# A change to a kernel

A Trainium2 kernel in raw Bass. Each change is traced through the code before it is run; then its result is given, and at the end why.

## The inputs

From the reference program:

~~~python
kernel_name = 'mk_gnn_preln_d2_gnn_r64_a2e471'
~~~

The reference program's inputs, by name, type and shape:

~~~text
x: float32 [100000, 128]
src: int32 [50000]
dst: int32 [50000]
edge_attr_20: float32 [50000, 20]
edge_weight: float32 [50000]
L0_gnn_W_l: float32 [128, 128]
L0_gnn_b_l: float32 [128]
L0_gnn_W_r: float32 [128, 128]
L0_gnn_b_r: float32 [128]
L0_gnn_att: float32 [4, 32]
L0_gnn_bias: float32 [128]
L1_gnn_W_in2f: float32 [128, 128]
L1_gnn_Wf1: float32 [20, 128]
L1_gnn_bf1: float32 [128]
L1_gnn_Wf2: float32 [128, 128]
L1_gnn_bf2: float32 [128]
L1_gnn_Wo1: float32 [128, 128]
L1_gnn_bo1: float32 [128]
L1_gnn_Wo2: float32 [128, 128]
L1_gnn_bo2: float32 [128]
~~~

## The kernel

This version passes the check below. Parts that the changes do not touch are left out, as marked.

~~~python
from contextlib import ExitStack
import concourse.bass as bass
from concourse import mybir
P = 128
F = 128
HEADS = 4
HC = F // HEADS
TILES = 4
C = TILES * P
J = 16
GROUP = J * P
QUADS = J // 4
J_ACT = J - 2
DST_ACT = 0
RX = 4
RN = 2
EPS = 1e-5
SLOPE = 0.2
SKIP = 1 << 20
EARLY = (1, 1)
ALU = mybir.AluOpType
ACT = mybir.ActivationFunctionType
F32 = mybir.dt.float32
BF16 = mybir.dt.bfloat16
I32 = mybir.dt.int32
def turn(k, u):
    return k + u // 2 + 1
def gnn(nc, x, src, dst, edge_attr, edge_weight, W_l, b_l, W_r, b_r, att, bias,
        W_in, Wf1, bf1, Wf2, bf2, Wo1, bo1, Wo2, bo2, out):
    N = x.shape[0]
    E = src.shape[0]
    RBF = edge_attr.shape[1]
    NC = -(-E // C)
    NC += NC % 2
    NG = -(-N // GROUP)
    FULL = E // C
    REST = E - FULL * C
    assert NG == NC // 2
    assert REST and NC == FULL + 1 and NC <= P and NC >= 6 and NG >= 4
    x1_dram = nc.dram_tensor("x1_dram", (N, F), F32).ap()
    x1_end_dram = nc.dram_tensor("x1_end_dram", (NC, P, TILES * F), F32).ap()
    sum_dram = nc.dram_tensor("sum_dram", (N + C, F), F32).ap()
    goes_dram = nc.dram_tensor("goes_dram", (NC, C), BF16).ap()
    src_dram = nc.dram_tensor("src_dram", (NC, C), F32).ap()
    keep_dram = nc.dram_tensor("keep_dram", (NC, C), BF16).ap()
    weight_dram = nc.dram_tensor("weight_dram", (NC, C), F32).ap()
    attr_dram = nc.dram_tensor("attr_dram", (NC * C, RBF), F32).ap()
    with ExitStack() as ctx:
        def sb(name, shape, dt=F32):
            return ctx.enter_context(nc.sbuf_tensor(name, shape, dt))
        def two(name, shape, dt=F32):
            return [sb(f"{name}{i}", shape, dt) for i in range(2)]
        def sem(name):
            return ctx.enter_context(nc.semaphore(name))
        def sems(name, n=2):
            return [sem(f"{name}{i}") for i in range(n)]
        bank = [ctx.enter_context(nc.psum_tensor(f"bank{i}", [P, 512], F32)) for i in range(8)]
# ... lines 58 to 75 left out
        ones3 = sb("ones3", [3, 512], BF16)
        index = sb("index", [P, 12 * NC], I32)
        columns = sb("columns", [P, 8 * NC])
        dump = sb("dump", [P, TILES])
# ... lines 80 to 83 left out
        def ring(name, n):
            return [sb(f"{name}{i}", [P, J * F]) for i in range(n)]
# ... lines 86 to 89 left out
        with ExitStack() as place:
            def at(name, shape, dt=F32):
                return place.enter_context(nc.sbuf_tensor(name, shape, dt))
# ... lines 93 to 101 left out
            def at2(name, shape, dt=F32):
                return [at(f"{name}{i}", shape, dt) for i in range(2)]
# ... lines 104 to 131 left out
        a_xd = two("a_xd", [P, TILES * F])
        a_ns = sb("a_ns", [P, TILES * F])
        a_nd = sb("a_nd", [P, TILES * F])
# ... lines 135 to 160 left out
        def stat(name, n, rings):
            return [{"six": sb(f"{name}_six{i}", [P, n, 6]),
                     "sum": sb(f"{name}_sum{i}", [P, n]),
                     "dif": sb(f"{name}_dif{i}", [P, n]),
                     "sq": sb(f"{name}_sq{i}", [P, n]),
                     "sq2": sb(f"{name}_sq2{i}", [P, n]),
                     "var": sb(f"{name}_var{i}", [P, n]),
                     "log": sb(f"{name}_log{i}", [P, n]),
                     "rstd": sb(f"{name}_rstd{i}", [P, n]),
                     "shift": sb(f"{name}_shift{i}", [P, n])}
                    for i in range(rings)]
        stat_d = stat("stat_d", J, 2)
        stat_e = stat("stat_e", 2 * TILES, 2)
        gidx = [sb(f"gidx{i}", [P, 8], I32) for i in range(2)]
        sidx = [sb(f"sidx{i}", [P, 4], I32) for i in range(2)]
# ... lines 176 to 221 left out
        N_CONST = 17
        N_RAW = 9
        in_slot = [len(range(i, NG, RN)) for i in range(RN)]
        HALF = NC // 2
        bound = N - 1
        ROUNDS = (NG - 1 - RX) // RX
        def early(s):
            return EARLY[s] * F
        def late(s):
            return 16 * (TILES - EARLY[1 - s])
        def node_rows(a, g):
            start = g * GROUP if not isinstance(g, int) or g < NG - 1 else N - GROUP
            return a[bass.ds(start, GROUP), :].rearrange("(p j) f -> p (j f)", p=P)
        block = ctx.enter_context(nc.Block())
        @block.sync
        def _(sp):
            def const(tile, a):
                sp.dma_start(tile, a).then_inc(load_const, 16)
# ... lines 240 to 252 left out
            def by_chunk(i, r0, r1, a):
                sp.dma_start(raw[r0:r1, i, :], a.rearrange("(r c) -> r c", c=C)).then_inc(load_raw, 16)
            def part(i, r, c0, a):
                sp.dma_start(raw[r:r + 1, i, c0:c0 + a.shape[0]], a.rearrange("(o c) -> o c", o=1)).then_inc(load_raw, 16)
# ... lines 257 to 281 left out
            def load(g, slot):
                sp.dma_start(d_x[slot][:, :], node_rows(x, g)).then_inc(xd_loaded[slot], 16)
            def store(g, slot):
                sp.wait_ge(d_x1_ready, QUADS * g + QUADS)
                sp.dma_start(node_rows(x1_dram, g), d_x1[slot % RN][:, :]).then_inc(x1_stored[slot % RN], 16)
            with sp.Fori(0, ROUNDS) as m:
                for i in range(RX):
                    store(m * RX + i, i)
                    load(m * RX + i + RX, i)
            for g in range(ROUNDS * RX, NG):
                if g == NG - 1:
                    sp.wait_ge(x1_stored[(g - 1) % RN], 16 * in_slot[(g - 1) % RN])
                store(g, g % RX)
                if g + RX < NG:
                    load(g + RX, g % RX)
            sp.wait_ge(store_setup, 96)
            sp.wait_ge(index_ready, 3)
            sum_flat = sum_dram.rearrange("n f -> (n f)")
            def clear(k):
                if isinstance(k, int) and k == NG - 1:
                    sp.dma_start(sum_flat[k * GROUP * F:(N + C) * F].rearrange("(p m) -> p m", p=P), zero[:, :]).then_inc(cleared, 16)
                else:
                    sp.dma_start(sum_flat[bass.ds(k * GROUP * F, GROUP * F)].rearrange("(p m) -> p m", p=P),
                                 zero[:, 0:J * F]).then_inc(cleared, 16)
            def load_gidx(k, u):
                s = u % 2
                sp.dma_start(gidx[s][:, :], index[:, bass.ds(12 * (2 * k + u), 8)]).then_inc(gidx_loaded[s], 16)
            def step_a(k, u, t0, gather=True, keep=True, end=True):
                s = u % 2
                if gather:
                    sp.wait_ge(src_gathered[s], 64 * turn(k, u))
                    sp.wait_ge(dst_gathered[s], 64 * turn(k, u))
                    load_gidx(k, u + 2)
                if keep:
                    if t0 >= 2:
                        sp.wait_ge(sum_scan, 2 * k + u - 1)
                    sp.dma_start(a_keep[s][:, :], keep_dram[bass.ds(2 * k + u, 1), :].broadcast_to([P, C])).then_inc(keep_loaded[s], 16)
                if end and t0 >= 3:
                    if t0 >= 5:
                        sp.wait_ge(early_scattered[1 - s], 16 * EARLY[1 - s] * turn(k, u - 5))
                        sp.sem_inc(sync_step, 1)
                    sp.dma_start(sidx[1 - s][:, :], index[:, bass.ds(12 * (2 * k + u - 3) + 8, 4)]).then_inc(sidx_ld[1 - s], 16)
                    sp.wait_ge(x1_ready, 2 * k + u - 2)
                    sp.dma_start(x1_end_dram[bass.ds(2 * k + u - 3, 1), :, :].rearrange("o p f -> (o p) f"),
                                 a_x1[1 - s][:, :]).then_inc(end_stored[1 - s], 16)
            load_gidx(0, 0)
            load_gidx(0, 1)
            for u in range(4):
                step_a(0, u, u)
                if u % 2:
                    clear(u // 2)
            with sp.Fori(2, HALF - 1) as k:
                for u in range(2):
                    step_a(k, u, 4 + u)
                clear(k)
            for u in range(5):
                step_a(HALF - 1, u, 4 + u, gather=False, keep=u < 2)
            clear(HALF - 1)
            for s in range(2):
                sp.wait_ge(end_stored[s], 16 * HALF)
                sp.wait_ge(early_scattered[s], 16 * EARLY[s] * HALF)
            sp.wait_ge(index_ready, 4)
            def load_rows_b(k, u, t0):
                s = u % 2
                t = 2 * k + u
                if t0 >= 2:
                    sp.wait_ge(b_xo_ready, t - 1)
                    sp.sem_inc(sync_step, 1)
                    sp.wait_ge(b_norm, t - 1)
                    sp.sem_inc(sync_step, 1)
                sp.dma_start(b_x[s][:, :], x1_end_dram[bass.ds(NC - 1 - t, 1), :, :].rearrange("o p f -> (o p) f")).then_inc(b_x_ld[s], 16)
                if t0 >= 2:
                    sp.wait_ge(x1_scattered[s], late(s) * turn(k, u - 2))
                    sp.sem_inc(sync_step, 1)
                sp.dma_start(sidx[s][:, :], index[:, bass.ds(12 * (NC - 1 - t) + 8, 4)]).then_inc(sidx_ld[s], 16)
                if t0 >= 2:
                    sp.wait_ge(b_fa_turned, t - 1)
                    sp.sem_inc(sync_step, 1)
                sp.dma_start(b_fa[s][:, :], attr_dram[bass.ds((NC - 1 - t) * C, C), :].rearrange("(p j) r -> p (j r)", p=P)).then_inc(b_fa_ld[s], 16)
            def step_b(k, u, t0, ahead=True):
                s = u % 2
# ... lines 363 to 365 left out
                if t0 >= 2:
                    sp.wait_ge(b_msg_ready, t - 1)
                    sp.sem_inc(sync_step, 1)
                sp.dma_start(b_goes[s][:, :], goes_dram[bass.ds(NC - 1 - t, 1), :].broadcast_to([P, C])).then_inc(b_goes_ld[s], 16)
                sp.dma_start(b_w[s][:, :], weight_dram[bass.ds(NC - 1 - t, 1), :].broadcast_to([P, C])).then_inc(b_w_ld[s], 16)
                if t0 >= 2:
                    sp.wait_ge(b_at_ready, t - 1)
                    sp.sem_inc(sync_step, 1)
                sp.dma_start(b_src[s][:, :], src_dram[bass.ds(NC - 1 - t, 1), :].broadcast_to([P, C])).then_inc(b_src_ld[s], 16)
                sp.dma_start(b_col[s][:, :], columns[:, bass.ds(8 * (NC - 1 - t), 8)]).then_inc(b_col_ld[s], 16)
            load_rows_b(0, 0, 0)
            for u in range(4):
                step_b(0, u, u)
            with sp.Fori(2, HALF - 1) as k:
                for u in range(2):
                    step_b(k, u, 4 + u)
# ... lines 382 to 385 left out
            def load_sums(g, slot):
                sp.dma_start(f_sums[slot][:, :], node_rows(sum_dram, g)).then_inc(f_sum_ld[slot], 16)
            def load_x1(g, slot):
                sp.dma_start(d_x[slot][:, :], node_rows(x1_dram, g)).then_inc(f_x1_ld[slot], 16)
            def step_f(g, slot, more=True):
                if more or g + RX < NG:
                    sp.wait_ge(f_turned, QUADS * g + QUADS)
                    load_sums(g + RX, slot)
                if more or g + RX - 1 < NG:
                    load_x1(g + RX - 1, (slot - 1) % RX)
                sp.wait_ge(f_out, QUADS * g + QUADS)
                sp.dma_start(node_rows(out, g), d_x1[slot % RN][:, :]).then_inc(out_stored[slot % RN], 16)
# ... lines 398 to 400 left out
            for g in range(RX):
                load_sums(g, g)
                if 0 < g < RX - 1:
                    load_x1(g, g)
            with sp.Fori(0, ROUNDS) as m:
                for i in range(RX):
                    step_f(m * RX + i, i)
# ... lines 408 to 414 left out
        def _(pool):
# ... lines 416 to 432 left out
            def gathers(k, u, t0):
                s = u % 2
                pool.wait_ge(gidx_loaded[s], 16 * turn(k, u))
                if t0 >= 2:
                    pool.wait_ge(norm_src, 2 * k + u - 1)
                pool.sem_inc(pool_step, 1)
                for j in range(TILES):
                    pool.indirect_dma_start(a_xs[s][:, j * F:(j + 1) * F], None, x,
                                            bass.IndirectOffsetOnAxis(ap=gidx[s][:, j:j + 1], axis=0)).then_inc(src_gathered[s], 16)
                if t0 >= 2:
                    pool.wait_ge(base_ready, 2 * k + u - 1)
                    pool.sem_inc(pool_step, 1)
                for j in range(TILES):
                    pool.indirect_dma_start(a_xd[s][:, j * F:(j + 1) * F], None, x,
                                            bass.IndirectOffsetOnAxis(ap=gidx[s][:, 4 + j:5 + j], axis=0)).then_inc(dst_gathered[s], 16)
            def early_scatters(k, u):
                s = u % 2
                pool.wait_ge(sidx_ld[s], 16 * turn(k, u))
                pool.wait_ge(early_ready, 2 * k + u + 1)
                pool.sem_inc(pool_step, 1)
                for j in range(EARLY[s]):
                    pool.indirect_dma_start(x1_dram, bass.IndirectOffsetOnAxis(ap=sidx[s][:, j:j + 1], axis=0),
                                            a_xo[s][:, j * F:(j + 1) * F], None,
                                            bounds_check=bound, oob_is_err=False).then_inc(early_scattered[s], 16)
            for i in range(RN):
                pool.wait_ge(x1_stored[i], 16 * in_slot[i])
# ... lines 459 to 467 left out
            def scatters(k, u):
                s = u % 2
                pool.wait_ge(sidx_ld[s], 16 * (turn(k, u) + HALF))
                pool.wait_ge(b_xo_ready, 2 * k + u + 1)
                pool.sem_inc(pool_step, 1)
                for j in range(EARLY[1 - s], TILES):
                    pool.indirect_dma_start(x1_dram, bass.IndirectOffsetOnAxis(ap=sidx[s][:, j:j + 1], axis=0),
                                            b_xo[s][:, j * F:(j + 1) * F], None,
                                            bounds_check=bound, oob_is_err=False).then_inc(x1_scattered[s], 16)
            def adds(k, u, first=False):
                s = u % 2
                pool.wait_ge(b_at_ready, 2 * k + u + 1)
                pool.wait_ge(b_sum_ready, 2 * k + u + 1)
                if not first:
                    pool.wait_ge(added[1 - s], 64 * turn(k, u - 1))
                pool.sem_inc(pool_step, 1)
                for j in range(TILES):
                    pool.indirect_dma_start(sum_dram, bass.IndirectOffsetOnAxis(ap=b_at[s][:, j:j + 1], axis=0),
                                            b_sum[s][:, j * F:(j + 1) * F], None, compute_op=ALU.add).then_inc(added[s], 16)
            for u in range(4):
                scatters(0, u)
# ... lines 489 to 494 left out
            for u in range(2):
                adds(HALF, u - 2)
        def statistics(dve, st, n, six_done, sumdif_done, sq_done, var_done, at, count):
            dve.wait_ge(six_done, count)
            dve.tensor_tensor(st["sum"][:, 0:n], st["six"][:, 0:n, 1], st["six"][:, 0:n, 4], ALU.add)
            dve.tensor_tensor(st["sq"][:, 0:n], st["six"][:, 0:n, 2], st["six"][:, 0:n, 5], ALU.add)
            dve.tensor_tensor(st["dif"][:, 0:n], st["six"][:, 0:n, 1], st["six"][:, 0:n, 4], ALU.subtract).then_inc(sumdif_done, 1)
            dve.wait_ge(sumdif_done, count)
            dve.scalar_tensor_tensor(out=st["sq2"][:, 0:n], in0=st["dif"][:, 0:n], scalar=F / 4.0, in1=st["dif"][:, 0:n],
                                     op0=ALU.mult, op1=ALU.mult).then_inc(sq_done, 1)
            dve.wait_ge(sq_done, count)
            dve.tensor_tensor(st["var"][:, 0:n], st["sq"][:, 0:n], st["sq2"][:, 0:n], ALU.add).then_inc(var_done, 1)
        def inverse_deviation(act, st, n, var_done, log_done, rstd_done, count):
            act.wait_ge(var_done, count)
            act.activation(st["log"][:, 0:n], st["var"][:, 0:n], ACT.Ln, scale=1.0 / F, bias=EPS).then_inc(log_done, 1)
            act.wait_ge(log_done, count)
            act.activation(st["rstd"][:, 0:n], st["log"][:, 0:n], ACT.Exp, scale=-0.5).then_inc(rstd_done, 1)
        def shifts(dve, st, n, rstd_done, shift_done, count):
            dve.wait_ge(rstd_done, count)
            dve.scalar_tensor_tensor(out=st["shift"][:, 0:n], in0=st["sum"][:, 0:n], scalar=-0.5, in1=st["rstd"][:, 0:n],
                                     op0=ALU.mult, op1=ALU.mult).then_inc(shift_done, 1)
        ONE = slice(0, 1)
        @block.vector
        def _(dve):
            n_setup = [0]
            def link(ins):
                n_setup[0] += 1
                ins.then_inc(setup, 1)
                dve.wait_ge(setup, n_setup[0])
# ... lines 524 to 529 left out
            dve.scalar_tensor_tensor(out=scatter_f[:, :], in0=goes_f[:, :], scalar=float(SKIP), in1=rawf[:, 1, :],
                                     op0=ALU.mult, op1=ALU.add).then_inc(keep_ready, 1)
            dve.tensor_copy(goes_b[:, :], goes_f[:, :]).then_inc(keep_ready, 1)
            dve.memset(ones[:, :], 1.0)
# ... lines 534 to 543 left out
            dve.tensor_scalar(att_lin[:, :], heads[:, :], cols[:, 0:1], SLOPE, ALU.mult, ALU.mult)
            dve.tensor_tensor(cols[:, 3:4], cols[:, 1:2], cols[:, 2:3], ALU.add).then_inc(weights_ready, 1)
            dve.tensor_scalar(bo1_all[:, :], ident[:, :], 0.0, cols[:, 5:6], ALU.mult, ALU.add)
            dve.tensor_scalar(cols[:, 6:7], cols[:, 5:6], -1.0, None, ALU.mult).then_inc(weights_ready, 1)
            dve.wait_ge(index_turned, 4)
            for j in range(TILES):
# ... lines 550 to 573 left out
            for j in range(TILES):
                last = dve.tensor_scalar(columns[:, :].rearrange("p (c i) -> p i c", i=8)[:, 4 + j, :],
                                         columns[:, :].rearrange("p (c i) -> p i c", i=8)[:, j, :],
                                         -1.0, dump[:, j:j + 1], ALU.mult, ALU.add)
            last.then_inc(index_ready, 1)
            def sums_d(g, slot, m, half):
                if half == 0:
                    dve.wait_ge(xd_loaded[slot], 16 * (m + 1))
                for j in range(half * J // 2, (half + 1) * J // 2):
                    last = dve.bn_stats(stat_d[slot % 2]["six"][:, j, :], d_x[slot][:, j * F:(j + 1) * F])
                if half:
                    last.then_inc(d_six, 1)
            def x1_d(g, slot, m, q):
                dve.wait_ge(d_mm, QUADS * g + q + 1)
                if q == 0 and not (isinstance(g, int) and g < RN):
                    dve.wait_ge(x1_stored[slot % RN], 16 * (RX // RN * m + slot // RN))
                dve.tensor_tensor(d_x1[slot % RN][:, q * 512:(q + 1) * 512], bank[2 + q % 2][:, :],
                                  d_x[slot][:, q * 512:(q + 1) * 512], ALU.add).then_inc(d_x1_ready, 1)
            def statistics_d(g, slot):
                if not (isinstance(g, int) and g < 2):
                    dve.wait_ge(d_norm_act, QUADS * (g - 1))
                    dve.wait_ge(d_norm_dve, g - 1)
                statistics(dve, stat_d[slot % 2], J, d_six, d_sumdif, d_sq, d_var, g, g + 1)
            def step_d(g, slot, m, front=True, back=True, back2=True, ahead=True):
# ... lines 598 to 600 left out
                if front:
                    st = stat_d[slot % 2]
                    shifts(dve, st, J, d_rstd, d_shift, g + 1)
                if back2:
                    x1_d(g - 2, *before2, 3)
                if front:
                    dve.wait_ge(d_shift, g + 1)
                    if not (isinstance(g, int) and g < RN):
                        dve.wait_ge(d_turned, QUADS * (g - 1))
                    for j in range(J_ACT, J):
                        last = dve.tensor_scalar(d_n[slot % RN][:, j * F:(j + 1) * F], d_x[slot][:, j * F:(j + 1) * F],
                                                 st["rstd"][:, j:j + 1], st["shift"][:, j:j + 1], ALU.mult, ALU.add)
                    last.then_inc(d_norm_dve, 1)
                if ahead:
# ... lines 615 to 622 left out
                    statistics_d(g + 1, after[0])
                if back:
                    x1_d(g - 1, *before, 2)
            sums_d(0, 0, 0, 0)
            sums_d(0, 0, 0, 1)
            statistics_d(0, 0)
            for g in range(RX):
                step_d(g, g, 0, back=g > 0, back2=g > 1)
            with dve.Fori(1, 1 + ROUNDS) as m:
                for i in range(RX):
                    step_d(m * RX + i, i, m)
            for g in range((1 + ROUNDS) * RX, NG + 1):
                step_d(g, g % RX, g // RX, front=g < NG, ahead=g < NG - 1)
            x1_d(NG - 1, (NG - 1) % RX, (NG - 1) // RX, 3)
            def sums_a(k, u):
                s = u % 2
                st = stat_e[s]
                dve.wait_ge(src_gathered[s], 64 * turn(k, u))
                for j in range(TILES):
                    dve.bn_stats(st["six"][:, j, :], a_xs[s][:, j * F:(j + 1) * F])
                dve.wait_ge(dst_gathered[s], 64 * turn(k, u))
                for j in range(TILES):
                    last = dve.bn_stats(st["six"][:, TILES + j, :], a_xd[s][:, j * F:(j + 1) * F])
                last.then_inc(six, 1)
            def norms_a(k, u, t0):
                s = u % 2
                t = 2 * k + u
                st = stat_e[s]
                if t0 >= 1:
                    dve.wait_ge(turned_dst, t)
                dve.wait_ge(shift, t + 1)
                for j in range(DST_ACT, TILES):
                    last = dve.tensor_scalar(a_nd[:, j * F:(j + 1) * F], a_xd[s][:, j * F:(j + 1) * F],
                                             st["rstd"][:, TILES + j:TILES + j + 1], st["shift"][:, TILES + j:TILES + j + 1],
                                             ALU.mult, ALU.add)
                last.then_inc(norm_dst, 1)
            def step_a(k, u, t0, ahead=True, front=True, mid=True, back=True):
                s = u % 2
                t = 2 * k + u
                o = 1 - s
                if mid:
                    dve.wait_ge(score_mm, t)
                    dve.wait_ge(keep_loaded[o], 16 * turn(k, u - 1))
                    if t0 == 1:
                        dve.memset(a_max[o][:, 0:1], 0.0).then_inc(max_carry, 1)
                        first = 0.0
                    else:
                        dve.tensor_copy(a_max[o][:, 0:1], a_max[s][:, C:C + 1]).then_inc(max_carry, 1)
                        first = a_max[s][:, C:C + 1]
                    dve.tensor_tensor_scan(a_max[o][:, 1:C + 1], a_keep[o][:, :], bank[5][:, :], first,
                                           ALU.mult, ALU.max).then_inc(max_scan, 1)
                    dve.wait_ge(max_carry, t)
                    dve.wait_ge(max_scan, t)
                    dve.tensor_tensor(a_d1[:, :], a_max[o][:, 0:C], a_max[o][:, 1:C + 1], ALU.subtract).then_inc(dif_decay, 1)
                    dve.tensor_tensor(a_d2[:, :], bank[5][:, :], a_max[o][:, 1:C + 1], ALU.subtract).then_inc(dif_score, 1)
                if back:
                    dve.wait_ge(out_turned, t - 1)
                    if t0 >= 4:
                        dve.wait_ge(end_stored[s], 16 * turn(k, u - 4))
                    dve.tensor_tensor(a_x1[s][:, :], bank[7][:, :], a_base[s][:, :], ALU.add).then_inc(x1_ready, 1)
                if ahead:
                    sums_a(k, u + 1)
                if back:
                    dve.wait_ge(x1_ready, t - 1)
                    if t0 >= 4:
                        dve.wait_ge(early_scattered[s], 16 * EARLY[s] * turn(k, u - 4))
                    dve.tensor_tensor(a_xo[s][:, 0:early(s)], a_x1[s][:, 0:early(s)], bo_row[:, 0:early(s)], ALU.add).then_inc(early_ready, 1)
                if front:
                    dve.wait_ge(base_mm, t + 1)
                    if back:
                        dve.wait_ge(x1_ready, t - 1)
                    dve.tensor_tensor(a_base[s][:, :], bank[6][:, :], a_xd[s][:, :], ALU.add).then_inc(base_ready, 1)
                if ahead:
                    statistics(dve, stat_e[o], 2 * TILES, six, sumdif, sq, var, t + 1, t + 2)
                if mid:
                    dve.wait_ge(exp_decay, t)
                    dve.scalar_tensor_tensor(out=a_dec[:, :], in0=a_decay[:, :], scalar=1.0, in1=a_keep[o][:, :],
                                             op0=ALU.min, op1=ALU.mult).then_inc(decay, 1)
                if ahead:
                    shifts(dve, stat_e[o], 2 * TILES, rstd, shift, t + 2)
                if mid:
                    dve.wait_ge(exp_score, t)
                    dve.wait_ge(decay, t)
                    dve.tensor_tensor_scan(a_den[o][:, :], a_dec[:, :], a_p[:, :], 0.0 if t0 == 1 else a_den[s][:, C - 1:C],
                                           ALU.mult, ALU.add).then_inc(den_scan, 1)
                    dve.tensor_tensor(a_pv[:, :], a_p[:, :], a_v[o][:, :], ALU.mult).then_inc(weighted, 1)
                    dve.wait_ge(den_scan, t)
                    dve.wait_ge(exp_self, t)
                    dve.tensor_tensor(a_all[:, :], a_den[o][:, :], a_ps[:, :], ALU.add).then_inc(den_all, 1)
                if mid:
                    dve.wait_ge(weighted, t)
                    dve.tensor_tensor_scan(a_sum[o][:, :], a_dec[:, :], a_pv[:, :], 0.0 if t0 == 1 else a_sum[s][:, C - 1:C],
                                           ALU.mult, ALU.add).then_inc(sum_scan, 1)
                if ahead:
                    norms_a(k, u + 1, t0 + 1)
                if mid:
                    dve.wait_ge(den_rec, t)
                    dve.wait_ge(sum_scan, t)
                    dve.tensor_tensor(a_o[o][:, :], a_sum[o][:, :], a_rec[:, :], ALU.mult).then_inc(att_out, 1)
            sums_a(0, 0)
            statistics(dve, stat_e[0], 2 * TILES, six, sumdif, sq, var, 0, 1)
            shifts(dve, stat_e[0], 2 * TILES, rstd, shift, 1)
            norms_a(0, 0, 0)
            for u in range(4):
                step_a(0, u, u, mid=u >= 1, back=u >= 2)
            with dve.Fori(2, HALF - 1) as k:
                for u in range(2):
                    step_a(k, u, 4 + u)
            step_a(HALF - 1, 0, 4)
            step_a(HALF - 1, 1, 5, ahead=False)
            step_a(HALF, 0, 4, ahead=False, front=False)
            step_a(HALF, 1, 5, ahead=False, front=False, mid=False)
            for s in range(2):
                dve.wait_ge(end_stored[s], 16 * HALF)
                dve.wait_ge(early_scattered[s], 16 * EARLY[s] * HALF)
            dve.memset(b_f[:, :], 1.0).then_inc(ones_set, 1)
            def sums_b(k, u, t0):
                s = u % 2
                dve.wait_ge(b_x_ld[s], 16 * turn(k, u))
                for j in range(TILES):
                    last = dve.bn_stats(stat_e[s]["six"][:, j, :], b_x[s][:, j * F:(j + 1) * F])
                last.then_inc(b_six, 1)
                statistics(dve, stat_e[s], TILES, b_six, b_sumdif, b_sq, b_var, 2 * k + u, 2 * k + u + 1)
                if t0 >= 2:
                    dve.wait_ge(x1_scattered[s], late(s) * turn(k, u - 2))
                dve.tensor_tensor(b_xo[s][:, early(1 - s):], b_x[s][:, early(1 - s):], bo_row[:, early(1 - s):], ALU.add).then_inc(b_xo_ready, 1)
            def step_b(k, u, t0, ahead=True, front=True, mid=True, back=True):
                s = u % 2
                o = 1 - s
                t = 2 * k + u
                if mid:
                    dve.wait_ge(b_hf, t)
                    dve.wait_ge(b_goes_ld[o], 16 * turn(k, u - 1))
                    dve.scalar_tensor_tensor(out=b_neg[:, :], in0=b_goes[o][:, :], scalar=1.0, in1=bank[3][:, :],
                                             op0=ALU.subtract, op1=ALU.mult).then_inc(b_neg_ready, 1)
                    dve.wait_ge(b_filter, t)
                    dve.wait_ge(b_w_ld[o], 16 * turn(k, u - 1))
                    dve.scalar_tensor_tensor(out=b_t[:, :], in0=bank[4][:, :], scalar=cols[:, 4:5], in1=b_w[o][:, :],
                                             op0=ALU.add, op1=ALU.mult).then_inc(b_t_ready, 1)
                    dve.wait_ge(b_neg_ready, t)
                    dve.tensor_tensor_scan(b_fill[o][:, ::-1], b_goes[o][:, ::-1], b_neg[:, ::-1],
                                           0.0 if t0 == 1 else b_fill[s][:, 0:1], ALU.mult, ALU.subtract).then_inc(b_fill_ready, 1)
                    dve.wait_ge(b_fill_ready, t)
                    dve.wait_ge(b_t_ready, t)
                    if t0 >= 2:
                        dve.wait_ge(b_msg_turned, t - 1)
                    dve.tensor_tensor(b_msg[:, :], b_fill[o][:, :], b_t[:, :], ALU.mult).then_inc(b_msg_ready, 1)
                if ahead:
                    sums_b(k, u + 1, t0 + 1)
                if front:
                    dve.wait_ge(b_ln_done, t + 1)
                    dve.scalar_tensor_tensor(out=b_s1[:, :], in0=bank[1][:, :], scalar=0.0, in1=b_ln[:, :],
                                             op0=ALU.max, op1=ALU.add).then_inc(b_s1_ready, 1)
                if mid:
                    dve.wait_ge(b_part1, t)
                    dve.tensor_tensor(b_rest[:, :], bank[5][:, :], b_rows[o][:, 0, :], ALU.subtract).then_inc(b_rest1, 1)
                if ahead:
                    shifts(dve, stat_e[o], TILES, b_rstd, b_shift, t + 2)
                if back:
                    dve.wait_ge(b_count, t - 1)
                    dve.scalar_tensor_tensor(out=b_dup[:, :], in0=bank[7][:, 0:TILES], scalar=1.0, in1=b_col[s][:, TILES:2 * TILES],
                                             op0=ALU.min, op1=ALU.mult).then_inc(b_dup_ready, 1)
                    dve.wait_ge(b_dup_ready, t - 1)
                    if t0 >= 4:
                        dve.wait_ge(added[s], 64 * turn(k, u - 4))
                    dve.tensor_tensor(b_at[s][:, :], b_dup[:, :], b_col[s][:, 0:TILES], ALU.add).then_inc(b_at_ready, 1)
                if mid:
                    dve.wait_ge(b_src_ld[o], 16 * turn(k, u - 1))
                    dve.wait_ge(b_col_ld[o], 16 * turn(k, u - 1))
                    if t0 >= 3:
                        dve.wait_ge(b_summed, t - 2)
# ... lines 794 to 803 left out
                    dve.tensor_tensor(b_before[:, :].rearrange("p (j c) -> p j c", j=TILES), own,
                                      lower[:, :].rearrange("p (j c) -> p j c", j=TILES), ALU.mult).then_inc(b_before_ready, 1)
            sums_b(0, 0, 0)
            shifts(dve, stat_e[0], TILES, b_rstd, b_shift, 1)
# ... lines 808 to 816 left out
            def f_ssp(c, q, c0):
                dve.wait_ge(f_ln, c + 1)
                if c0 >= 2:
                    dve.wait_ge(f_y, c - 1)
                dve.scalar_tensor_tensor(out=f_ssp_out[q % 2][:, :], in0=bank[q][:, :], scalar=cols[:, 6:7],
                                         in1=f_ln_out[q % 2][:, :], op0=ALU.max, op1=ALU.add).then_inc(f_s, 1)
            def f_rows(c, q, slot, m, c0):
                dve.wait_ge(f_y, c + 1)
                if q == 0:
                    dve.wait_ge(f_x1_ld[slot], 16 * (m + 1))
                    if c0 >= QUADS * RN:
                        dve.wait_ge(out_stored[slot % RN], 16 * (RX // RN * m + slot // RN))
                dve.tensor_tensor(d_x1[slot % RN][:, q * 512:(q + 1) * 512], bank[4 + q][:, :],
                                  d_x[slot][:, q * 512:(q + 1) * 512], ALU.add).then_inc(f_out, 1)
            def f_group(g, slot, m, g0):
                for q in range(QUADS):
                    f_ssp(QUADS * g + q, q, QUADS * g0 + q)
                    if q >= 2:
                        f_rows(QUADS * g + q - 2, q - 2, slot, m, QUADS * g0 + q - 2)
                    elif g0:
                        f_rows(QUADS * g + q - 2, QUADS + q - 2, (slot - 1) % RX, m if slot else m - 1, QUADS * g0 + q - 2)
            for g in range(RX):
                f_group(g, g, 0, g)
            with dve.Fori(1, 1 + ROUNDS) as m:
                for i in range(RX):
                    f_group(m * RX + i, i, m, RX)
# ... lines 843 to 847 left out
        def _(act):
            act.preload_act_table_set("natural_log_exp_and_others")
            def step_d(g, slot, front=True, back=True, ahead=True):
                if front:
                    act.wait_ge(d_shift, g + 1)
                    if not (isinstance(g, int) and g < RN):
                        act.wait_ge(d_turned, QUADS * (g - 1))
                for q in range(QUADS):
                    if back:
                        c = QUADS * (g - 1) + q
                        act.wait_ge(d_turned, c + 1)
                        if not (isinstance(c, int) and c < 2):
                            act.wait_ge(d_mm, c - 1)
                        act.activation(turned[q % 2][:, :], bank[q % 2][:, :], ACT.Relu).then_inc(d_relu, 1)
                    if front:
                        for j in range(4 * q, min(4 * q + 4, J_ACT)):
                            last = act.activation(d_n[slot % RN][:, j * F:(j + 1) * F], d_x[slot][:, j * F:(j + 1) * F], ACT.Relu,
                                                  scale=stat_d[slot % 2]["rstd"][:, j:j + 1], bias=stat_d[slot % 2]["shift"][:, j:j + 1])
                        last.then_inc(d_norm_act, 1)
                if ahead:
                    if not (isinstance(g, int) and g < 1):
                        act.wait_ge(d_norm_dve, g)
                    inverse_deviation(act, stat_d[(slot + 1) % 2], J, d_var, d_log, d_rstd, g + 2)
            inverse_deviation(act, stat_d[0], J, d_var, d_log, d_rstd, 1)
            for g in range(RX):
                step_d(g, g, back=g > 0)
            with act.Fori(1, 1 + ROUNDS) as m:
                for i in range(RX):
                    step_d(m * RX + i, i)
            for g in range((1 + ROUNDS) * RX, NG + 1):
                step_d(g, g % RX, front=g < NG, ahead=g < NG - 1)
            def norm_tile(to, rows, st, n, j):
                return act.activation(to[:, j * F:(j + 1) * F], rows[:, j * F:(j + 1) * F], ACT.Relu,
                                      scale=st["rstd"][:, n:n + 1], bias=st["shift"][:, n:n + 1])
            def norms_dst(k, u, t0):
                s = u % 2
                t = 2 * k + u
                act.wait_ge(shift, t + 1)
                if t0 >= 1:
                    act.wait_ge(turned_dst, t)
                for j in range(DST_ACT):
                    norm_tile(a_nd, a_xd[s], stat_e[s], TILES + j, j)
            def norms_src(k, u):
                s = u % 2
                for j in range(TILES):
                    last = norm_tile(a_ns, a_xs[s], stat_e[s], j, j)
                last.then_inc(norm_src, 1)
            def step_a(k, u, t0, ahead=True, front=True, mid=True):
                s = u % 2
                o = 1 - s
                t = 2 * k + u
                if front:
                    act.wait_ge(turned_src, t + 1)
                    if t0 >= 1:
                        act.wait_ge(edge_mm, t)
                    act.activation(a_hs[:, :], bank[0][:, :], ACT.Copy)
                    act.wait_ge(turned_dst, t + 1)
                    act.activation(a_hd[:, :], bank[1][:, :], ACT.Relu).then_inc(h_dst, 1)
                if mid:
                    act.wait_ge(dif_decay, t)
                    act.activation(a_decay[:, :], a_d1[:, :], ACT.Exp).then_inc(exp_decay, 1)
                    act.wait_ge(dif_score, t)
                    act.activation(a_p[:, :], a_d2[:, :], ACT.Exp).then_inc(exp_score, 1)
                    act.activation(a_ps[:, :], a_max[o][:, 1:C + 1], ACT.Exp, scale=-1.0).then_inc(exp_self, 1)
                if front:
                    act.wait_ge(self_mm, t + 1)
                    if t0 >= 1:
                        act.wait_ge(score_mm, t)
                    act.activation(a_us[:, :], bank[2][:, :], ACT.Relu, bias=cols[:, 3:4]).then_inc(self_relu, 1)
                if ahead:
                    inverse_deviation(act, stat_e[o], 2 * TILES, var, log_var, rstd, t + 2)
                if front:
                    act.wait_ge(v_mm, t + 1)
                    act.activation(a_v[s][:, :], bank[3][:, :], ACT.Copy).then_inc(v_copied, 1)
                if ahead:
                    norms_dst(k, u + 1, t0 + 1)
                if ahead:
                    norms_src(k, u + 1)
                if front:
                    act.wait_ge(edge_mm, t + 1)
                    act.activation(a_u[:, :], bank[4][:, :], ACT.Relu, bias=cols[:, 3:4]).then_inc(edge_relu, 1)
                if mid:
                    act.wait_ge(den_all, t)
                    act.activation(a_log[:, :], a_all[:, :], ACT.Ln).then_inc(den_log, 1)
                    act.wait_ge(den_log, t)
                    act.activation(a_rec[:, :], a_log[:, :], ACT.Exp, scale=-1.0).then_inc(den_rec, 1)
            act.wait_ge(weights_ready, 1)
            inverse_deviation(act, stat_e[0], 2 * TILES, var, log_var, rstd, 1)
            norms_dst(0, 0, 0)
            norms_src(0, 0)
            for u in range(4):
                step_a(0, u, u, mid=u >= 1)
            with act.Fori(2, HALF - 1) as k:
                for u in range(2):
                    step_a(k, u, 4 + u)
            step_a(HALF - 1, 0, 4)
            step_a(HALF - 1, 1, 5, ahead=False)
            step_a(HALF, 0, 4, ahead=False, front=False)
            def softplus(z, ab, ex, ln, z_done, abs_done, exp_done, ln_done, count, bias=0.0, between=lambda: None):
                act.wait_ge(z_done, count)
                act.activation(ab[:, :], z[:, :], ACT.Abs, bias=bias).then_inc(abs_done, 1)
                between()
                act.wait_ge(abs_done, count)
                act.activation(ex[:, :], ab[:, :], ACT.Exp, scale=-1.0).then_inc(exp_done, 1)
                act.wait_ge(exp_done, count)
                act.activation(ln[:, :], ex[:, :], ACT.Ln, scale=0.5, bias=0.5).then_inc(ln_done, 1)
            def norms_b(k, u, t0):
                s = u % 2
                t = 2 * k + u
                st = stat_e[s]
                act.wait_ge(b_shift, t + 1)
                if t0 >= 1:
                    act.wait_ge(b_turned, t)
                for j in range(TILES):
                    last = act.activation(b_n[:, j * F:(j + 1) * F], b_x[s][:, j * F:(j + 1) * F], ACT.Relu,
                                          scale=st["rstd"][:, j:j + 1], bias=st["shift"][:, j:j + 1])
                last.then_inc(b_norm, 1)
            def step_b(k, u, t0, ahead=True, front=True, mid=True, back=True):
# ... lines 966 to 984 left out
                if ahead:
                    inverse_deviation(act, stat_e[o], TILES, b_var, b_logv, b_rstd, t + 2)
                if mid:
                    act.wait_ge(b_rest1, t)
                    act.activation(b_rows[o][:, 1, :], b_rest[:, :], ACT.Copy).then_inc(b_part2, 1)
                if back:
                    act.wait_ge(b_summed, t - 1)
                    if t0 >= 4:
                        act.wait_ge(added[s], 64 * turn(k, u - 4))
                    act.activation(b_sum[s][:, :], bank[6][:, :], ACT.Copy).then_inc(b_sum_ready, 1)
                if ahead:
                    norms_b(k, u + 1, t0 + 1)
            act.wait_ge(ones_set, 1)
            inverse_deviation(act, stat_e[0], TILES, b_var, b_logv, b_rstd, 1)
            norms_b(0, 0, 0)
            for u in range(4):
                step_b(0, u, u, mid=u >= 1, back=u >= 2)
            with act.Fori(2, HALF - 1) as k:
                for u in range(2):
                    step_b(k, u, 4 + u)
# ... lines 1005 to 1008 left out
            def f_abs_of(c, q):
                act.wait_ge(f_turned, c + 1)
                act.activation(f_abs_out[q % 2][:, :], bank[q][:, :], ACT.Abs, bias=cols[:, 5:6]).then_inc(f_abs, 1)
            def f_network(c, q, c0, ahead=True):
                act.wait_ge(f_abs, c + 1)
                act.activation(f_exp_out[q % 2][:, :], f_abs_out[q % 2][:, :], ACT.Exp, scale=-1.0).then_inc(f_exp, 1)
                if ahead:
                    f_abs_of(c + 1, (q + 1) % QUADS)
                act.wait_ge(f_exp, c + 1)
                if c0 >= 2:
                    act.wait_ge(f_s, c - 1)
                act.activation(f_ln_out[q % 2][:, :], f_exp_out[q % 2][:, :], ACT.Ln, scale=0.5, bias=0.5).then_inc(f_ln, 1)
# ... lines 1021 to 1029 left out
        def _(pe):
            def turn_tiles(to, tiles, n=TILES, width=F):
                for j in range(n):
                    last = pe.transpose(to[0:width, j * P:(j + 1) * P], tiles[:, j * width:(j + 1) * width], ident[:, :])
                return last
# ... lines 1035 to 1045 left out
            def d_turn(g, slot, q):
                c = QUADS * g + q
                pe.wait_ge(d_norm_act, QUADS * g + q + 1)
                if q == QUADS - 1:
                    pe.wait_ge(d_norm_dve, g + 1)
                if not (isinstance(c, int) and c < 2):
                    pe.wait_ge(d_relu, c - 1)
                turn_tiles(bank[q % 2], d_n[slot % RN][:, q * 512:(q + 1) * 512]).then_inc(d_turned, 1)
            def d_multiply(g, q):
                c = QUADS * g + q
                to = bank[2 + q % 2]
                if not (isinstance(c, int) and c < 2):
                    pe.wait_ge(d_x1_ready, c - 1)
                pe.matmul(to[:, :], ones3[:, 0:P], bias_d3[:, :, :].rearrange("k j f -> k (j f)"), start=True, stop=False)
                pe.wait_ge(d_relu, c + 1)
                for j in range(4):
                    last = pe.matmul(to[:, j * F:(j + 1) * F], turned[q % 2][:, j * P:(j + 1) * P], wl[:, :],
                                     start=False, stop=(j == 3))
                last.then_inc(d_mm, 1)
            def step_d(g, slot):
                d_turn(g, slot, 0)
                for q in range(1, QUADS):
                    d_turn(g, slot, q)
                    d_multiply(g, q - 1)
                d_multiply(g, QUADS - 1)
# ... lines 1071 to 1078 left out
            def turn_a(t):
                pe.wait_ge(norm_src, t + 1)
                turn_tiles(bank[0], a_ns).then_inc(turned_src, 1)
            def step_a(k, u, t0, ahead=True, front=True, back=True):
                s = u % 2
                t = 2 * k + u
                if front:
                    pe.wait_ge(norm_dst, t + 1)
                    turn_tiles(bank[1], a_nd).then_inc(turned_dst, 1)
                if back:
                    pe.wait_ge(att_out, t - 1)
                    if t0 >= 3:
                        pe.wait_ge(x1_ready, t - 2)
                    turn_tiles(bank[7], a_o[s]).then_inc(out_turned, 1)
                if front:
                    if t0 >= 1:
                        pe.wait_ge(base_ready, t)
                    pe.matmul(bank[6][:, :], ones3[:, 0:P], bias3[:, :, :].rearrange("k j f -> k (j f)"), start=True, stop=False)
                    pe.wait_ge(h_dst, t + 1)
                    for j in range(TILES):
                        last = pe.matmul(bank[6][:, j * F:(j + 1) * F], a_hd[:, j * P:(j + 1) * P], wl[:, :],
                                         start=False, stop=(j == TILES - 1))
                    last.then_inc(base_mm, 1)
                    if t0 >= 1:
                        pe.wait_ge(edge_relu, t)
                    pe.matmul(bank[2][:, :], wlr[:, :], a_hd[:, :], start=True, stop=True).then_inc(self_mm, 1)
                    pe.matmul(bank[3][:, :], neg_wl[:, :], a_hd[:, :], start=True, stop=False)
                    pe.matmul(bank[3][:, :], wl[:, :], a_hs[:, :], start=False, stop=True).then_inc(v_mm, 1)
                    pe.matmul(bank[4][:, :], wl[:, :], a_hs[:, :], start=True, stop=False)
                    pe.matmul(bank[4][:, :], wr[:, :], a_hd[:, :], start=False, stop=True).then_inc(edge_mm, 1)
                    if t0 >= 1:
                        pe.wait_ge(dif_score, t)
                    pe.wait_ge(self_relu, t + 1)
                    pe.matmul(bank[5][:, :], neg_att_relu[:, :], a_us[:, :], start=True, stop=False)
                    pe.wait_ge(v_copied, t + 1)
                    pe.matmul(bank[5][:, :], att_lin[:, :], a_v[s][:, :], start=False, stop=False)
                if ahead:
                    turn_a(t + 1)
                if front:
                    pe.wait_ge(edge_relu, t + 1)
                    pe.matmul(bank[5][:, :], att_relu[:, :], a_u[:, :], start=False, stop=True).then_inc(score_mm, 1)
# ... lines 1120 to 1129 left out
            def step_b(k, u, t0, front=True, mid=True, back=True):
                s = u % 2
                t = 2 * k + u
                if front:
                    pe.wait_ge(b_fa_ld[s], 16 * turn(k, u))
                    if t0 >= 1:
                        pe.wait_ge(b_f_ready, t)
# ... lines 1137 to 1188 left out
            def f_turn(c, q, slot, m, c0):
                if q == 0:
                    pe.wait_ge(f_sum_ld[slot], 16 * (m + 1))
                if c0 >= 4:
                    pe.wait_ge(f_s, c - 3)
                turn_tiles(bank[q], f_sums[slot][:, q * 512:(q + 1) * 512]).then_inc(f_turned, 1)
            def f_second(c, q, c0):
                if c0 >= 4:
                    pe.wait_ge(f_out, c - 3)
                pe.wait_ge(f_s, c + 1)
                for j in range(TILES):
                    last = pe.matmul(bank[4 + q][:, j * F:(j + 1) * F], f_ssp_out[q % 2][:, j * P:(j + 1) * P], wo2[:, :],
                                     start=True, stop=True)
                last.then_inc(f_y, 1)
            def f_group(g, slot, m, g0):
                for q in range(QUADS):
                    c, c0 = QUADS * g + q, QUADS * g0 + q
                    f_turn(c, q, slot, m, c0)
                    if c0 >= 2:
                        f_second(c - 2, (q - 2) % QUADS, c0 - 2)
# ... lines 1209 to 1218 left out
_INS = ['x', 'src', 'dst', 'edge_attr_20', 'edge_weight', 'L0_gnn_W_l', 'L0_gnn_b_l', 'L0_gnn_W_r', 'L0_gnn_b_r',
        'L0_gnn_att', 'L0_gnn_bias', 'L1_gnn_W_in2f', 'L1_gnn_Wf1', 'L1_gnn_bf1', 'L1_gnn_Wf2', 'L1_gnn_bf2',
        'L1_gnn_Wo1', 'L1_gnn_bo1', 'L1_gnn_Wo2', 'L1_gnn_bo2']
def kernel(**inputs):
# ... lines 1223 to 1228 left out
    for name in _INS:
        a = _np.ascontiguousarray(inputs[name])
        arrays[f"in_{name}"] = a
        args.append(nc.dram_tensor(f"in_{name}", a.shape, _mybir.dt.from_np(a.dtype), kind="ExternalInput").ap())
    out = nc.dram_tensor("out", inputs['x'].shape, _mybir.dt.float32, kind="ExternalOutput").ap()
# ... lines 1234 to 1237 left out
~~~

## The check

Each version is built for the chip and then run in the instruction-level simulator with its race detector on. The run must end, and the outputs must be finite and agree with the reference within bounds. A version can fail by a data race, a semaphore race, a deadlock, NaN or inf, wrong values, a read of memory that it has not written, or a refusal by the build. The simulator fills memory that was never written with NaN and refuses most reads of bytes that still belong to an earlier tile.

## Change 1, to the kernel above

~~~diff
--- before.py
+++ after.py
@@ -11,7 +11,6 @@
 GROUP = J * P
 QUADS = J // 4
 J_ACT = J - 2
-DST_ACT = 0
 RX = 4
 RN = 2
 EPS = 1e-5
@@ -308,6 +307,11 @@
                 sp.dma_start(gidx[s][:, :], index[:, bass.ds(12 * (2 * k + u), 8)]).then_inc(gidx_loaded[s], 16)
             def step_a(k, u, t0, gather=True, keep=True, end=True):
                 s = u % 2
+                if end and t0 >= 3:
+                    if t0 >= 5:
+                        sp.wait_ge(early_scattered[1 - s], 16 * EARLY[1 - s] * turn(k, u - 5))
+                        sp.sem_inc(sync_step, 1)
+                    sp.dma_start(sidx[1 - s][:, :], index[:, bass.ds(12 * (2 * k + u - 3) + 8, 4)]).then_inc(sidx_ld[1 - s], 16)
                 if gather:
                     sp.wait_ge(src_gathered[s], 64 * turn(k, u))
                     sp.wait_ge(dst_gathered[s], 64 * turn(k, u))
@@ -317,10 +321,6 @@
                         sp.wait_ge(sum_scan, 2 * k + u - 1)
                     sp.dma_start(a_keep[s][:, :], keep_dram[bass.ds(2 * k + u, 1), :].broadcast_to([P, C])).then_inc(keep_loaded[s], 16)
                 if end and t0 >= 3:
-                    if t0 >= 5:
-                        sp.wait_ge(early_scattered[1 - s], 16 * EARLY[1 - s] * turn(k, u - 5))
-                        sp.sem_inc(sync_step, 1)
-                    sp.dma_start(sidx[1 - s][:, :], index[:, bass.ds(12 * (2 * k + u - 3) + 8, 4)]).then_inc(sidx_ld[1 - s], 16)
                     sp.wait_ge(x1_ready, 2 * k + u - 2)
                     sp.dma_start(x1_end_dram[bass.ds(2 * k + u - 3, 1), :, :].rearrange("o p f -> (o p) f"),
                                  a_x1[1 - s][:, :]).then_inc(end_stored[1 - s], 16)
@@ -644,18 +644,6 @@
                 for j in range(TILES):
                     last = dve.bn_stats(st["six"][:, TILES + j, :], a_xd[s][:, j * F:(j + 1) * F])
                 last.then_inc(six, 1)
-            def norms_a(k, u, t0):
-                s = u % 2
-                t = 2 * k + u
-                st = stat_e[s]
-                if t0 >= 1:
-                    dve.wait_ge(turned_dst, t)
-                dve.wait_ge(shift, t + 1)
-                for j in range(DST_ACT, TILES):
-                    last = dve.tensor_scalar(a_nd[:, j * F:(j + 1) * F], a_xd[s][:, j * F:(j + 1) * F],
-                                             st["rstd"][:, TILES + j:TILES + j + 1], st["shift"][:, TILES + j:TILES + j + 1],
-                                             ALU.mult, ALU.add)
-                last.then_inc(norm_dst, 1)
             def step_a(k, u, t0, ahead=True, front=True, mid=True, back=True):
                 s = u % 2
                 t = 2 * k + u
@@ -713,8 +701,6 @@
                     dve.wait_ge(weighted, t)
                     dve.tensor_tensor_scan(a_sum[o][:, :], a_dec[:, :], a_pv[:, :], 0.0 if t0 == 1 else a_sum[s][:, C - 1:C],
                                            ALU.mult, ALU.add).then_inc(sum_scan, 1)
-                if ahead:
-                    norms_a(k, u + 1, t0 + 1)
                 if mid:
                     dve.wait_ge(den_rec, t)
                     dve.wait_ge(sum_scan, t)
@@ -722,7 +708,6 @@
             sums_a(0, 0)
             statistics(dve, stat_e[0], 2 * TILES, six, sumdif, sq, var, 0, 1)
             shifts(dve, stat_e[0], 2 * TILES, rstd, shift, 1)
-            norms_a(0, 0, 0)
             for u in range(4):
                 step_a(0, u, u, mid=u >= 1, back=u >= 2)
             with dve.Fori(2, HALF - 1) as k:
@@ -885,10 +870,12 @@
                 act.wait_ge(shift, t + 1)
                 if t0 >= 1:
                     act.wait_ge(turned_dst, t)
-                for j in range(DST_ACT):
-                    norm_tile(a_nd, a_xd[s], stat_e[s], TILES + j, j)
+                for j in range(TILES):
+                    last = norm_tile(a_nd, a_xd[s], stat_e[s], TILES + j, j)
+                last.then_inc(norm_dst, 1)
             def norms_src(k, u):
                 s = u % 2
+                act.wait_ge(shift, 2 * k + u + 1)
                 for j in range(TILES):
                     last = norm_tile(a_ns, a_xs[s], stat_e[s], j, j)
                 last.then_inc(norm_src, 1)
@@ -920,8 +907,6 @@
                     act.wait_ge(v_mm, t + 1)
                     act.activation(a_v[s][:, :], bank[3][:, :], ACT.Copy).then_inc(v_copied, 1)
                 if ahead:
-                    norms_dst(k, u + 1, t0 + 1)
-                if ahead:
                     norms_src(k, u + 1)
                 if front:
                     act.wait_ge(edge_mm, t + 1)
@@ -931,10 +916,12 @@
                     act.activation(a_log[:, :], a_all[:, :], ACT.Ln).then_inc(den_log, 1)
                     act.wait_ge(den_log, t)
                     act.activation(a_rec[:, :], a_log[:, :], ACT.Exp, scale=-1.0).then_inc(den_rec, 1)
+                if ahead:
+                    norms_dst(k, u + 1, t0 + 1)
             act.wait_ge(weights_ready, 1)
             inverse_deviation(act, stat_e[0], 2 * TILES, var, log_var, rstd, 1)
+            norms_src(0, 0)
             norms_dst(0, 0, 0)
-            norms_src(0, 0)
             for u in range(4):
                 step_a(0, u, u, mid=u >= 1)
             with act.Fori(2, HALF - 1) as k:
~~~

### Trace

**Step 1. Hunks.**
- Constants: `DST_ACT = 0` goes.
- SP `step_a`, two hunks: the wait on `early_scattered[1 - s]`, the `sync_step` increment and the load of `sidx[1 - s]` move from after the `a_keep` load to the head of the step.
- DVE, three hunks: `norms_a`, its call inside `step_a` and its first call go. The buffer is `a_nd`; the semaphores are `turned_dst`, `shift`, `norm_dst`.
- ACT `norms_dst`: all four tiles of `a_nd`, with `norm_dst` raised here. `norms_src` gets its own wait on `shift`.
- ACT `step_a`: `norms_dst` moves behind `den_rec`. In the prologue `norms_src(0, 0)` comes first.

**Step 2. Values in `a_nd`.** The old DVE line stored `x * rstd + shift` with no Relu. ACT now stores `ACT.Relu` of it. PE transposes it into bank 1, and ACT evacuates with `act.activation(a_hd[:, :], bank[1][:, :], ACT.Relu)`. Relu twice equals Relu once, so `a_hd` is the same. The statistic columns are `TILES + j`, as before; `scale` and `bias` are [P,1] fp32 pointers in SBUF, as `norms_src` already uses them.

**Step 3. Is each ACT read of `rstd` and `shift` ordered?** The Trainium skill, on the Vector engine, warns that a same-engine result used as the next scalar operand can be stale, for a ScalarE accumulator too, so a wait is needed. `norms_src(0, 0)` now waits `shift >= 1`; DVE raises that after waiting on `rstd >= 1`, so ACT's own Exp has landed. In a middle trip t = 6, `norms_src` for edge 7 waits `2 * k + u + 1` = 8, and step 6's `shifts` raises 8. `norms_dst` waits 8 as well. The wait that `norms_src` formerly took from `norms_dst` before it is restated by `act.wait_ge(shift, 2 * k + u + 1)`.

**Step 4. Overwrites of the statistics.** Edge 7 uses `stat_e[1]`. Its `shift` column is next written for edge 9 in DVE step 8, after `rstd >= 10`. ACT makes that rstd in its step 8, behind `norms_dst` of edge 7 at the end of step 6; the ACT queue is strict FIFO per the Trainium skill's TensorE page. ACT's rewrite of `rstd` is behind `var`, which DVE raises after its `shifts` read and after a `base_mm` wait that follows ACT's own reads. Closed.

**Step 5. `a_nd` between ACT and PE.** Edge t+1 is written after `turned_dst >= t + 1`, meaning PE finished transposing edge t. PE reads after `norm_dst >= t + 2`, raised once per edge by the last of four ACT tiles. Prologue: one increment for edge 0. Steps 0 to NC-2 have `ahead` true and give the rest; step NC-1 has it false. The total is NC, and PE's last wait is NC.

**Step 6. `a_xd` reuse.** The gather of edge t into slot s waits `base_ready >= t - 1`, the add of edge t-2. That add waits `base_mm`, whose matmuls wait `h_dst`, which follows `turned_dst`, which follows ACT's `norm_dst` of edge t-2. The ACT reads are therefore finished before the gather writes. `a_xs` keeps its wait on `norm_src`, and `a_ns` is rewritten only after this step's `turned_src` wait.

**Step 7. Waits lost on DVE: `turned_dst` and `shift`.** Does a DVE write depend on them?
- `a_o[o]` at step t was last read by PE for edge t-3, `out_turned` count t-2; DVE's `out_turned >= t - 1` in the same step covers it.
- `st["sum"]`, read by `shifts`, is rewritten two steps later by the same engine, and the path shift, ACT norms, PE, `base_mm` orders the two.
- `att_out` keeps its waits on `den_rec` and `sum_scan`.

Nothing remained hanging on the removed pair.

**Step 8. Can the later `norms_dst` close a cycle?** ACT step t ends with `den_all >= t`, two activations, then `norms_dst` of t+1. PE step t+1 starts with `norm_dst >= t + 2`. For t = 5, DVE needs, before `den_all` 5:
- `score_mm` 5 from PE step 4;
- `out_turned` 4 and `base_mm` 6 from PE step 5;
- `rstd` 7, `exp_decay` 5, `exp_score` 5 and `exp_self` 5 from earlier in ACT step 5.

PE step 5 needs `norm_dst` 6 from the end of ACT step 4, `att_out` 4 from DVE step 4, and `h_dst`, `self_relu`, `v_copied` from ACT step 5 ahead of `den_all`. Its `turn_a(6)` needs `norm_src` 7, which ACT does before its wait on `edge_mm` 6; PE raises `edge_mm` before `turn_a`. ACT's `var` 7 comes after DVE's `base_ready`, which needs `base_mm` 6. Nothing reaches PE step 6. At t = 0 `mid` is false, so `norms_dst(0, 1)` waits only on `shift` 2 and `turned_dst` 1, both available.

**Step 9. SP: is the early `sidx` load safe?** At t = 2k+1 the wait count is `turn(k, -4)` = k-1; edge 2k-4 is index k-2 of its slot, count k-1. At t = 2k it is `turn(k, -5)` = k-2; edge 2k-5 is index k-3, count k-2. Both are the exact previous reader of `sidx[1 - s]`, and edge t-3's scatter cannot increment before this load. At t = 3 and 4 no wait exists, and none is needed: first use of each slot. Is `index` columns 8..11 complete by t = 3? Step 2 already waited on `src_gathered[0] >= 128` and `sum_scan >= 1`, and DVE raises the latter after its whole setup. Closed by that wait.

**Step 10. SP: can the moved wait block?** It now precedes `load_gidx(t+2)` and the `a_keep` load of t. The Pool loop that places `early_scatters` is left out. The printed DVE line waits `early_scattered` of edge t-4 before `base_ready` of step t, and the gather of t+2 needs that `base_ready`; so in the passing code the scatter of t-5 stands before the gather of t+1 on Pool. The most it can stand behind is the gather of t, whose indices were loaded in SP step t-2. `early_ready` of t-5 comes from DVE step t-3, needing `keep_loaded` of t-4, the gathers of t-2 and older stores. No cycle. In the tail (`gather=False`, `keep=u < 2`) the load is followed directly by the `x1_ready` wait, as before, at u = 2, 3 and 4.

**Step 11. Storage and names.** `a_nd` may overlay setup tiles. ACT's first write waits `shift` 1, which DVE raises after setup and after gathers that SP released behind `store_setup >= 96`. `DST_ACT` and `norms_a` have no remaining use in the printed lines; `kernel` and the B-phase `step_b`, with parts left out, are not guessed at.

**Step 12. Weighing.** The riskiest new access is ACT's write of `a_nd` against PE's transpose, closed by `act.wait_ge(turned_dst, t)`; next is `norms_src` reading `shift`, closed by its new wait. The cycle check through `den_all` and the moved `sidx` wait both came out open-ended with no loop. The forecast is that the version should pass.

Verdict before the run: it passes the check (chance of passing: 88 in 100).

### Result

The version failed with a data race.

~~~text
RaceCondition: Single-core race (core 0)
WRITE(sidx1) without proper synchronization with prior op READ(sidx1) that updates early_scattered1 to 16, but this WRITE only waited on early_scattered1 >= 0. The current op is SDMA packets on HWDGE queue of SP (qSPDynamicHW) engines 0,1,2,3,4,5,6,7,8,9,10,11,12,13,14,15 (#155 on engine 0).
Prior Instruction I-939 :  PL DMACopy out=[dt.float32@x1_dram_set:[[128, 100000], [1, 128]]] in=[dt.float32@a_xo1_set:[[512, 128], [1, 128]], dt.int32@sidx1_set:[[4, 128], [1, 1]], R[Pool_val_99999_937]] queue=qPoolDynamic mode=Copy oob_is_err=False cce_op=AluOpType.bypass single_packet=False ant_dge_precooked=False  update:S[early_scattered1]+=16
Current Instruction I-249 :  SP DMACopy out=[dt.int32@sidx1_set:[[4, 128], [1, 4]]] in=[dt.int32@index_set:R[SP_tmp_247][[1176, 128], [1, 4]]] queue=qSPDynamicHW mode=Copy oob_is_err=True cce_op=AluOpType.bypass single_packet=False ant_dge_precooked=False  update:S[sidx_ld1]+=16
~~~

## Why change 1 failed

Another version passed the same check. Against the failing version:

~~~diff
--- before.py
+++ after.py
@@ -326,16 +326,16 @@
                                  a_x1[1 - s][:, :]).then_inc(end_stored[1 - s], 16)
             load_gidx(0, 0)
             load_gidx(0, 1)
-            for u in range(4):
+            for u in range(6):
                 step_a(0, u, u)
                 if u % 2:
                     clear(u // 2)
-            with sp.Fori(2, HALF - 1) as k:
+            with sp.Fori(3, HALF - 1) as k:
                 for u in range(2):
-                    step_a(k, u, 4 + u)
+                    step_a(k, u, 6 + u)
                 clear(k)
             for u in range(5):
-                step_a(HALF - 1, u, 4 + u, gather=False, keep=u < 2)
+                step_a(HALF - 1, u, 6 + u, gather=False, keep=u < 2)
             clear(HALF - 1)
             for s in range(2):
                 sp.wait_ge(end_stored[s], 16 * HALF)
~~~

Inside `sp.Fori(2, HALF - 1)` the body calls `step_a(k, u, 4 + u)`. For `u = 0`, `t0` is the constant 4 on every trip, so `if t0 >= 5` never emits the wait on `early_scattered[1]`.

At k = 2 (t = 4) the load of `sidx[1]` is its first fill. At k = 3 (t = 6) it overwrites the indices that edge 1's scatter reads, and that scatter takes `early_scattered1` to 16. The needed wait is `16 * EARLY[1] * turn(3, -5)` = 16; the message reports `>= 0`. I-249 is likely this loop-body load.

In the passing kernel the load stood behind `sp.wait_ge(sum_scan, 2 * k + u - 1)`, here 5. DVE raises `sum_scan` to 5 in its step 5, after waiting `early_scattered[1]` for `16 * EARLY[1] * turn(2, -3)` = 16. The move put the load ahead of that indirect cover.

The repair peels two more steps and passes `6 + u` in loop and tail, so the explicit wait runs at every reuse. That cures the fault.

The deciding rule is in the Trainium skill's DMA page: dependent DMAs on different queues are ordered by a completion semaphore, not by the order of issue. A chip has the same missing order, so a late scatter could take edge 3's indices; no chip run shows how often.

The trace in hindsight. Step 9 went wrong where it gave every even t a wait: "At t = 2k it is `turn(k, -5)` = k-2". Its remark that t = 3 and 4 need no wait is true of those two steps. The step treated `t0` as the edge number t and assumed that the wait exists from t = 5 on. The printed call `step_a(k, u, 4 + u)` inside `sp.Fori(2, HALF - 1)` fixes `t0` at 4 for every even edge, and the tail's `step_a(HALF - 1, u, 4 + u, ...)` repeats it at u = 0. The count k-2 that the step computed for t = 2k is right, but in the loop's and the tail's u = 0 steps no SP instruction ahead of the load waits for it. One hand-run trip at k = 3, u = 0 would have shown this.

Nor did the trace list the waits that the load moved ahead of; apart from DVE's own `att_out` wait in step 7, `sum_scan` was mentioned only for the setup of `index`. Step 10 examined whether the moved wait could block, without noticing that the loop's `u = 0` steps have none. Step 12's pass inherits the error. The trace named no second fault.

To carry over. When a DMA load is moved earlier on its queue, list every wait it now precedes, and trace what each one implied about the last reader of the destination. Evaluate build-time guards such as `t0 >= 5` with the constant that the loop body passes, not with the runtime edge number.
